# A change to a kernel

A Trainium2 kernel in Tile for eight cores. Each change is traced through the code before it is run; then its result is given, and at the end why.

## The reference

~~~python
import numpy as np
import jax
import jax.numpy as jnp
def _softmax(x, axis=-1):
    return jax.nn.softmax(x, axis=axis)
def _gelu(x):
    return jax.nn.gelu(x, approximate=True)
def _silu(x):
    return jax.nn.silu(x)
def _sigmoid(x):
    return jax.nn.sigmoid(x)
def _layernorm(x, axis=-1, eps=1e-5):
    m = jnp.mean(x, axis=axis, keepdims=True)
    v = jnp.var(x, axis=axis, keepdims=True)
    return (x - m) / jnp.sqrt(v + eps)
def _scatter_add(tgt, idx, src, axis=0):
    return tgt.at[idx].add(src)
def _segment_sum(src, seg, n):
    return jax.ops.segment_sum(src, seg, n)
kernel_name = 'mk_adj_resnorm_d2_adj_64_948a06'
def setup_float32(seed: int = 0):
    np.random.seed(seed)
    _w = jnp.asarray
    def _rec_inputs():
        import jax
        import jax.numpy as jnp
        _gk = jax.random.key(0)
        x = -0.006082 + 1.001 * jax.random.normal(jax.random.fold_in(_gk, 1), (128, 128, 64), jnp.float32)
        _w = (1.0 + jnp.arange(128, dtype=jnp.float32)) ** -0.5
        _w = _w / _w.mean()
        _pij = jnp.clip(0.0625 * _w[:, None] * _w[None, :], 0.0, 1.0)
        _a = jax.random.uniform(jax.random.fold_in(_gk, 2), (128, 128, 128)) < _pij
        _a = jnp.logical_or(_a, jnp.swapaxes(_a, -1, -2))
        _a = jnp.logical_or(_a, jnp.eye(128, dtype=bool))
        _af = _a.astype(jnp.float32)
        _af = _af * jax.random.uniform(jax.random.fold_in(_gk, 3), (128, 128, 128), jnp.float32, 0.05, 4.42607)
        adj = _af
        return x, adj
    x, adj = _rec_inputs()
    def _L0_gnn_setup():
        import jax, jax.numpy as jnp
        import numpy as np
        key = jax.random.key(0)
        ks = jax.random.split(key, 6)
        B, N, F, H, O = (2, 512, 64, 192, 64)
        x = jax.random.normal(ks[0], (B, N, F), dtype=jnp.float32)
        adj = jax.random.normal(ks[1], (B, N, N), dtype=jnp.float32)
        W1 = jax.random.normal(ks[2], (2 * F, H), dtype=jnp.float32) * (1.0 / np.sqrt(2 * F))
        b1 = jax.random.normal(ks[3], (H,), dtype=jnp.float32) * 0.02
        W2 = jax.random.normal(ks[4], (H, O), dtype=jnp.float32) * (1.0 / np.sqrt(H))
        b2 = jax.random.normal(ks[5], (O,), dtype=jnp.float32) * 0.02
        return {'x': x, 'adj': adj, 'W1': W1, 'b1': b1, 'W2': W2, 'b2': b2}
    _L0_gnn_all = _L0_gnn_setup()
    _L0_gnn_in = {k: v for k, v in _L0_gnn_all.items() if k in ('W1', 'b1', 'W2', 'b2', )}
    del _L0_gnn_all
    def _L1_gnn_setup():
        import jax, jax.numpy as jnp
        import numpy as np
        B, N, H = (4, 4096, 64)
        key = jax.random.key(0)
        ks = jax.random.split(key, 12)
        s = 1.0 / np.sqrt(H)
        h = jax.random.normal(ks[0], (B, N, H), dtype=jnp.float32)
        A = jax.random.uniform(ks[1], (B, N, N), dtype=jnp.float32)
        W1 = jax.random.normal(ks[2], (H, H), dtype=jnp.float32) * s
        b1 = jnp.zeros((H,), dtype=jnp.float32)
        W2 = jax.random.normal(ks[3], (H, H), dtype=jnp.float32) * s
        b2 = jnp.zeros((H,), dtype=jnp.float32)
        W_ih = jax.random.normal(ks[4], (3 * H, H), dtype=jnp.float32) * s
        b_ih = jnp.zeros((3 * H,), dtype=jnp.float32)
        W_hh = jax.random.normal(ks[5], (3 * H, H), dtype=jnp.float32) * s
        b_hh = jnp.zeros((3 * H,), dtype=jnp.float32)
        return {'h': h, 'A': A, 'W1': W1, 'b1': b1, 'W2': W2, 'b2': b2, 'W_ih': W_ih, 'b_ih': b_ih, 'W_hh': W_hh, 'b_hh': b_hh}
    _L1_gnn_all = _L1_gnn_setup()
    _L1_gnn_in = {k: v for k, v in _L1_gnn_all.items() if k in ('W1', 'b1', 'W2', 'b2', 'W_ih', 'b_ih', 'W_hh', 'b_hh', )}
    del _L1_gnn_all
    return {
        "x": x,
        "adj": adj,
        "L0_gnn_W1": _L0_gnn_in["W1"],
        "L0_gnn_b1": _L0_gnn_in["b1"],
        "L0_gnn_W2": _L0_gnn_in["W2"],
        "L0_gnn_b2": _L0_gnn_in["b2"],
        "L1_gnn_W1": _L1_gnn_in["W1"],
        "L1_gnn_b1": _L1_gnn_in["b1"],
        "L1_gnn_W2": _L1_gnn_in["W2"],
        "L1_gnn_b2": _L1_gnn_in["b2"],
        "L1_gnn_W_ih": _L1_gnn_in["W_ih"],
        "L1_gnn_b_ih": _L1_gnn_in["b_ih"],
        "L1_gnn_W_hh": _L1_gnn_in["W_hh"],
        "L1_gnn_b_hh": _L1_gnn_in["b_hh"],
    }
def reference_float32(x, adj, L0_gnn_W1, L0_gnn_b1, L0_gnn_W2, L0_gnn_b2, L1_gnn_W1, L1_gnn_b1, L1_gnn_W2, L1_gnn_b2, L1_gnn_W_ih, L1_gnn_b_ih, L1_gnn_W_hh, L1_gnn_b_hh):
    import jax
    import jax.numpy as jnp
    def _L0_gnn_ref(x, adj, W1, b1, W2, b2):
        import jax, jax.numpy as jnp
        import numpy as np
        F = x.shape[-1]
        mask = (adj > 0.0).astype(x.dtype)
        W1a, W1b = (W1[:F], W1[F:])
        xj_proj = x @ W1a
        diff = x[:, :, None, :] - x[:, None, :, :]
        h = jax.nn.relu(xj_proj[:, :, None, :] + diff @ W1b + b1)
        hm = jnp.einsum('bjkh,bjk->bjh', h, mask)
        deg = jnp.sum(mask, axis=-1)
        return hm @ W2 + deg[..., None] * b2
    def _L1_gnn_ref(h, A, W1, b1, W2, b2, W_ih, b_ih, W_hh, b_hh):
        import jax, jax.numpy as jnp
        import numpy as np
        B, N, H = (4, 4096, 64)
        m = jax.nn.relu(jnp.einsum('bnh,hk->bnk', h, W1) + b1)
        m = jax.nn.relu(jnp.einsum('bnh,hk->bnk', m, W2) + b2)
        msg = jax.nn.relu(jnp.einsum('bij,bjh->bih', A, m))
        gi = jnp.einsum('bnh,gh->bng', msg, W_ih) + b_ih
        gh = jnp.einsum('bnh,gh->bng', h, W_hh) + b_hh
        i_r, i_z, i_n = jnp.split(gi, 3, axis=-1)
        h_r, h_z, h_n = jnp.split(gh, 3, axis=-1)
        r = jax.nn.sigmoid(i_r + h_r)
        z = jax.nn.sigmoid(i_z + h_z)
        n = jnp.tanh(i_n + r * h_n)
        return (1.0 - z) * n + z * h
    x = _layernorm(x + _L0_gnn_ref(x, adj, L0_gnn_W1, L0_gnn_b1, L0_gnn_W2, L0_gnn_b2), axis=-1)
    x = _layernorm(x + _L1_gnn_ref(x, adj, L1_gnn_W1, L1_gnn_b1, L1_gnn_W2, L1_gnn_b2, L1_gnn_W_ih, L1_gnn_b_ih, L1_gnn_W_hh, L1_gnn_b_hh), axis=-1)
    return x
_drawn_inputs = setup_float32
def setup_float32(seed=0):
    import zlib
    import numpy as np
    out = dict(_drawn_inputs(seed))
    spreads = {'L1_gnn_b1': (0.0, 0.1),
     'L1_gnn_b2': (0.0, 0.1),
     'L1_gnn_b_ih': (0.0, 0.8),
     'L1_gnn_b_hh': (0.0, 0.8)}
    factors = {'L0_gnn_b1': 3.024}
    for name, (base, spread) in spreads.items():
        noise = np.random.default_rng([zlib.crc32(name.encode()), seed]).standard_normal(out[name].shape)
        drawn = base * np.exp(spread * noise) if base else spread * noise
        out[name] = jnp.asarray(drawn.astype(out[name].dtype))
    for name, factor in factors.items():
        out[name] = (out[name] * factor).astype(out[name].dtype)
    return out
def setup_inputs():
    return {k: jnp.asarray(v).astype(jnp.bfloat16) for k, v in setup_float32(0).items()}
def reference(**inputs):
    out = reference_float32(**{k: v.astype(jnp.float32) for k, v in inputs.items()})
    return jax.tree.map(lambda v: v.astype(jnp.bfloat16), out)
~~~

## The kernel

This version passes the check below.

~~~python
import concourse.bass as bass
from concourse import mybir
from concourse.masks import make_identity
from contextlib import ExitStack
from types import SimpleNamespace
F32 = mybir.dt.float32
BF = mybir.dt.bfloat16
ALU = mybir.AluOpType
ACTF = mybir.ActivationFunctionType
NB = 16
SIZES = (2, 4, 4, 4, 2)
STARTS = (0, 2, 6, 10, 14)
NG = len(SIZES)
BIAS = 0.8
GM = max(SIZES)
LSIZES = (2, 4, 4, 3, 2, 1)
LSTARTS = (0, 2, 6, 10, 13, 15)
NL = len(LSIZES)
PG = {STARTS[g] + q: (g, q) for g in range(NG) for q in range(SIZES[g])}
H = 192
S1N = 16
S2N = 8
V2 = 96
LIMIT = V2
MAGIC = 12582912.0
UO = (0, 2, 4, 1, 3, 5)
OFF = 255.0
MAXP = ((0, 0), (0, 1), (1, 0), (1, 1), (2, 0), (3, 0))
ORDER0 = tuple(("p", i, a) for i in range(4) for a in range(2)) + (("o", 0), ("o", 1), ("o", 2))
ORDER = (("p", 0, 0), ("p", 2, 1), ("p", 0, 1), ("o", 0), ("p", 1, 0), ("o", 1), ("p", 1, 1), ("o", 2), ("p", 2, 0), ("p", 3, 0), ("p", 3, 1))
class Clock:
    def __init__(self):
        self.t = {"PE": 0.0, "ACT": 0.0, "DVE": 0.0, "POOL": 0.0}
        self.w, self.r, self.psum, self.hist = {}, {}, set(), {}
        self.last = 0.0
    def lat(self, src, dst):
        return 0.06 if src == dst else 0.18
    def op(self, eng, out, ins, cost):
        start = self.t[eng]
        for k in ins + [out]:
            if k in self.w:
                f, e = self.w[k]
                if not (e == eng == "PE"):
                    start = max(start, f + self.lat(e, eng))
        if out in self.r:
            f, e = self.r[out]
            if e != eng:
                start = max(start, f + self.lat(e, eng))
        end = start + cost
        self.t[eng] = end
        self.w[out] = (end, eng)
        for k in ins:
            if k not in self.r or self.r[k][0] < end:
                self.r[k] = (end, eng)
        self.last = max(self.last, end)
    def psum_tile(self, name, key, bufs):
        h = self.hist.setdefault(key, [])
        if len(h) >= bufs:
            p = h[-bufs]
            self.w[name] = (max(self.w.get(p, (0, ""))[0], self.r.get(p, (0, ""))[0]), "PSUM")
        h.append(name)
        self.psum.add(name)
    def next_free(self, key, bufs):
        h = self.hist.get(key, [])
        if len(h) < bufs:
            return 0.0
        p = h[-bufs]
        return max(self.w.get(p, (0, ""))[0], self.r.get(p, (0, ""))[0]) + 0.18
class Engine:
    def __init__(self, ck, eng, name):
        self.ck, self.eng, self.name = ck, eng, name
    def cost(self, m, out, ins, kw):
        n = 1
        for d in out.shape[1:]:
            n *= d
        ck = self.ck
        onps = any(a.tensor.name in ck.psum for a in [out] + ins)
        if self.name == "PE":
            c = max(n, 64) * (0.833 if ck.t["PE"] < 9 else 0.513) / 1e3
            return c / 4 if out.tensor.name.startswith("hm") else c
        if self.name == "ACT":
            return (0.051 if onps else 0.12) + 0.833 * n / 1e3
        if self.name == "DVE":
            if m == "bn_stats":
                return 0.135
            sixteen = not onps and all(a.dtype == BF for a in [out] + ins if a.shape[1:] != (1,))
            rate = 1 if not sixteen else {"tensor_scalar": 4, "tensor_copy": 2, "tensor_tensor": 2, "memset": 2}.get(m, 1)
            return 0.068 + n / 0.96 / rate / 1e3
        if m == "memset":
            return 0.066 + 0.83 * n / 1e3
        op = kw.get("op")
        if op == ALU.pow:
            return 0.5 + 0.16 * (n - 1)
        if m == "tensor_scalar" and kw.get("op0") == ALU.is_equal:
            return 0.133 + 2.18 * n / 1e3
        return 0.133 + (0.83 if m == "tensor_copy" else 1.05) * n / 1e3
    def __getattr__(self, m):
        f = getattr(self.eng, m)
        def g(*a, **kw):
            res = f(*a, **kw)
            aps = [v for v in a if hasattr(v, "tensor")]
            out = kw.get("out", aps[0] if aps else None)
            ins = [v for v in aps if v is not out] + [v for k, v in kw.items() if k != "out" and hasattr(v, "tensor")]
            if out is not None:
                self.ck.op(self.name, out.tensor.name, [v.tensor.name for v in ins], self.cost(m, out, ins, kw))
            return res
        return g
def input_shard_spec():
    s = ("core_a", "core_b", "hbm")
    return {"x": (s, None, None), "adj": (s, None, None)}
def kernel(tc, ins, outs):
    nc = tc.nc
    x, adj, out = ins["x"], ins["adj"], outs[0]
    SUB, MUL, ADD, MAX = ALU.subtract, ALU.mult, ALU.add, ALU.max
    ck = Clock()
    PE, A, V, P = (Engine(ck, e, n) for e, n in ((nc.tensor, "PE"), (nc.scalar, "ACT"), (nc.vector, "DVE"), (nc.gpsimd, "POOL")))
    es0 = ExitStack()
    es = ExitStack()
    fin = es0.enter_context(tc.tile_pool(name="fin", bufs=1))
    pool = lambda name, bufs, **kw: es.enter_context(tc.tile_pool(name=name, bufs=bufs, **kw))
    cst = es0.enter_context(tc.tile_pool(name="cst", bufs=1))
    dram = es0.enter_context(tc.tile_pool(name="dram", bufs=1, space=bass.MemoryType.DRAM))
    E = SimpleNamespace()
    E.psD = pool("psD", 4, space=bass.MemoryType.PSUM)
    E.psH = pool("psH", 1, space=bass.MemoryType.PSUM)
    E.psM = pool("psM", 3, space=bass.MemoryType.PSUM)
    E.pq = pool("pq", 9)
    E.pxp = pool("pxp", 8)
    E.rp = pool("rp", 30)
    E.oh = pool("oh", 2)
    E.grp = pool("grp", 2)
    E.grl = pool("grl", 4)
    E.sm = pool("sm", 4)
    ms = es0.enter_context(ExitStack())
    ms.enter_context(tc.manual_schedule(engines={mybir.EngineType.PE, mybir.EngineType.Activation, mybir.EngineType.DVE, mybir.EngineType.Pool}))
    adjn = cst.tile([128, NB, 128], BF, name="adjn")
    xn = cst.tile([128, NB, 65], BF, name="xn")
    wt = cst.tile([65, 2, H], BF, name="wt")
    g0 = SIZES[0]
    warm = cst.tile([128, 1], F32, name="warm")
    V.memset(warm[:], 0.0)
    V.memset(xn[:, :, 64:65], 1.0)
    nc.sync.dma_start(out=adjn[:, 0:g0, :], in_=adj[0:g0].rearrange("b j k -> j b k"))
    nc.sync.dma_start(out=xn[:, 0:g0, 0:64], in_=x[0:g0].rearrange("b n f -> n b f"))
    nc.sync.dma_start(out=wt[0:64], in_=ins["L0_gnn_W1"].rearrange("(t f) h -> f t h", t=2))
    V.memset(wt[64:65, 1, :], 0.0)
    nc.sync.dma_start(out=wt[64:65, 0, :], in_=ins["L0_gnn_b1"][None, :])
    A.activation(out=warm[:], in_=warm[:], func=ACTF.Sigmoid)
    for a, e in ((2, 6), (6, NB)):
        nc.sync.dma_start(out=adjn[:, a:e, :], in_=adj[a:e].rearrange("b j k -> j b k"))
        nc.sync.dma_start(out=xn[:, a:e, 0:64], in_=x[a:e].rearrange("b n f -> n b f"))
    for v, t in ((adjn, 2.6), (xn, 2.9), (wt, 3.4)):
        ck.w[v[:].tensor.name] = (t, "DMA")
    ident = cst.tile([128, 128], BF, name="ident")
    make_identity(nc, ident[:])
    uinc = cst.tile([128, 128], BF, name="uinc")
    P.memset(uinc[:], 1.0)
    P.affine_select(out=uinc[:], in_=uinc[:], pattern=[[1, 128]], compare_op=ALU.is_ge, fill=0.0, base=0, channel_multiplier=-1)
    iov = cst.tile([128, V2], F32, name="iov")
    P.iota(iov[:], pattern=[[1, V2]], base=0, channel_multiplier=0, allow_small_or_imprecise_dtypes=True)
    ustr = cst.tile([128, 128], BF, name="ustr")
    V.tensor_tensor(out=ustr[:], in0=uinc[:], in1=ident[:], op=SUB)
    uoff = cst.tile([128, 128], BF, name="uoff")
    V.scalar_tensor_tensor(out=uoff[:], in0=ident[:], scalar=-OFF, in1=uinc[:], op0=MUL, op1=ADD)
    ones = cst.tile([128, 128], BF, name="ones")
    V.memset(ones[:], 1.0)
    offc = cst.tile([128, 1], F32, name="offc")
    V.memset(offc[:], OFF)
    w1 = cst.tile([65, 2, H], BF, name="w1")
    nident = cst.tile([128, 128], BF, name="nident")
    P.tensor_scalar(out=nident[:], in0=ident[:], scalar1=-1.0, scalar2=0.0, op0=MUL, op1=ADD)
    e1 = cst.tile([128, 4, 4, 32], BF, name="e1")
    for p in range(4):
        P.tensor_copy(out=e1[:, p], in_=nident[:, 32 * p:32 * p + 32][:, None, :].broadcast_to([128, 4, 32]))
    w2 = cst.tile([128, 2, 64], BF, name="w2")
    w2l = cst.tile([96, 2, 64], BF, name="w2l")
    b2bc = cst.tile([128, 64], BF, name="b2bc")
    g1 = cst.tile([65, 65], BF, name="g1")
    g2 = cst.tile([65, 64], BF, name="g2")
    wih = cst.tile([65, 192], BF, name="wih")
    whh = cst.tile([65, 192], BF, name="whh")
    stks = [cst.tile([65, GM, 128], BF, name=f"stk{i}") for i in range(2)]
    cofr = cst.tile([128, GM, V2], BF, name="cofr")
    b1n = cst.tile([128, 32], BF, name="b1n")
    b1p = cst.tile([128, 32], BF, name="b1p")
    b2s = cst.tile([128, 2, 32], BF, name="b2s")
    hsb = []
    for i in range(3):
        m = cst.tile([128, 2, 256], BF, name=f"hsb{i}")
        P.memset(m[:, :, H:], 0.0)
        hsb.append(m)
    x1s = []
    for i in range(2):
        t = cst.tile([128, GM, 65], BF, name=f"x1_{i}")
        V.memset(t[:, :, 64:65], 1.0)
        x1s.append(t)
    b2z = cst.tile([128, 32], BF, name="b2z")
    V.memset(b2z[:], 0.0)
    stall = cst.tile([128, 3, NB], F32, name="stall")
    live, sparse = [0], [True]
    tasks = []
    def need():
        while live[0] >= 3:
            yield
    def ptile(which, bufs, shape, dt, name, **kw):
        t = getattr(E, which).tile(shape, dt, name=name, **kw)
        if sparse[0]:
            ck.psum_tile(t[:].tensor.name, which, bufs)
        return t
    def ps(shape, dt, name):
        live[0] += 1
        return ptile("psM", 3, shape, dt, name, tag="m")
    def free():
        live[0] -= 1
    half = cst.tile([128, GM], F32, name="half")
    V.memset(half[:], -0.5)
    V.memset(cofr[:], 0.0)
    P.tensor_scalar(out=cofr[0:1], in0=iov[0:1][:, None, :].broadcast_to([1, GM, V2]), scalar1=float(S2N), scalar2=float(S1N), op0=MUL, op1=ADD)
    def late_constants():
        for t in stks:
            P.memset(t[64:65], 1.0)
        iv = lambda n: ident[:].rearrange("p (s v) -> p s v", v=n)
        f32_ = cst.tile([128, 2, 32], BF, name="f32_")
        P.tensor_tensor(out=f32_[:], in0=iv(32)[:, 0:2], in1=iv(32)[:, 2:4], op=ADD)
        P.tensor_tensor(out=b1p[:], in0=f32_[:, 0], in1=f32_[:, 1], op=ADD)
        P.tensor_scalar(out=b1n[:], in0=b1p[:], scalar1=-1.0, scalar2=0.0, op0=MUL, op1=ADD)
        P.memset(b2s[:], 0.0)
        for c in range(2):
            P.tensor_tensor(out=b2s[:, c, 16 * c:16 * c + 16], in0=b1p[:, 0:16], in1=b1p[:, 16:32], op=ADD)
        P.memset(w2[:], 0.0)
        P.memset(g1[:], 0.0)
        P.memset(g1[64:65, 64:65], 1.0)
        nc.sync.dma_start(out=w2[:, 0, :], in_=ins["L0_gnn_W2"][0:128, :])
        nc.sync.dma_start(out=w2[0:64, 1, :], in_=ins["L0_gnn_W2"][128:192, :])
        nc.sync.dma_start(out=w2l[:], in_=ins["L0_gnn_W2"].rearrange("(t p) h -> p t h", t=2))
        nc.sync.dma_start(out=b2bc[:], in_=ins["L0_gnn_b2"][None, :].broadcast_to([128, 64]))
        nc.sync.dma_start(out=g1[0:64, 0:64], in_=ins["L1_gnn_W1"][:, :])
        nc.sync.dma_start(out=g1[64:65, 0:64], in_=ins["L1_gnn_b1"][None, :])
        nc.sync.dma_start(out=g2[0:64], in_=ins["L1_gnn_W2"][:, :])
        nc.sync.dma_start(out=g2[64:65], in_=ins["L1_gnn_b2"][None, :])
        nc.sync.dma_start(out=wih[64:65, 0:64], in_=ins["L1_gnn_b_ih"][None, 128:192])
        nc.sync.dma_start(out=wih[64:65, 64:192], in_=ins["L1_gnn_b_ih"][None, 0:128])
        nc.sync.dma_start(out=whh[64:65, :], in_=ins["L1_gnn_b_hh"][None, :])
        wstk = cst.tile([96, 2, 128], BF, name="wstk")
        nc.sync.dma_start(out=wstk[:, :, 0:64], in_=ins["L1_gnn_W_ih"].rearrange("(t p) h -> p t h", t=2))
        nc.sync.dma_start(out=wstk[:, :, 64:128], in_=ins["L1_gnn_W_hh"].rearrange("(t p) h -> p t h", t=2))
        for _ in range(24):
            yield
        yield from need()
        pw = ps([128, 2, 96], BF, "pw")
        for t in range(2):
            PE.transpose(pw[:, t, :], wstk[:, t, :], ident[0:96, 0:96])
        yield
        yield
        pwf = pw[:].rearrange("p t g -> p (t g)")
        A.copy(wih[0:64, 64:192], pwf[0:64, 0:128])
        A.copy(wih[0:64, 0:64], pwf[0:64, 128:192])
        A.copy(whh[0:64, :], pwf[64:128, :])
        free()
        yield
    scr = [dram.tile([32, 4, H], BF, name=f"scr{b}") for b in range(NB)]
    outacc = fin.tile([128, NB, 64], BF, name="outacc")
    every = fin.tile([128, 8, NB, 64], BF, name="every")
    S2R, RDY = {}, {}
    S, RPN, AE, PX, HT, R = {}, {}, {}, {}, {}, {}
    AT, MT, S1, S2, AVT, NINV, MD = {}, {}, {}, {}, {}, {}, {}
    s1n, s2n = [0] * NG, [0] * NG
    flat = lambda t: t.rearrange("p a k -> p (a k)")
    def prep_p(g):
        G, b0 = SIZES[g], STARTS[g]
        yield from need()
        pt = ps([65, GM, 128], BF, "pt")
        for q in range(G):
            PE.transpose(pt[:, q, :], xn[:, b0 + q, :], ident[:])
        yield
        xt = E.grp.tile([65, GM, 128], BF, name="xtr")
        A.copy(xt[:, 0:G], pt[:, 0:G])
        free()
        yield
        if g == 0:
            V.scalar_tensor_tensor(out=w1[:, 0, :], in0=wt[:, 0, :], scalar=-1.0, in1=wt[:, 1, :], op0=MUL, op1=SUB)
            V.tensor_scalar(out=w1[:, 1, :], in0=wt[:, 1, :], scalar1=-1.0, scalar2=None, op0=MUL)
        else:
            yield
        for q in range(G):
            b = b0 + q
            yield from need()
            pp = ps([128, 2, H], F32, "pp")
            PE.matmul(flat(pp[:]), xt[:, q, :], flat(w1[:]), start=True, stop=True)
            yield
            s = E.pq.tile([128, 2, H], BF, name="s")
            A.copy(s[:], pp[:])
            free()
            S[b] = s
            if g > 0:
                nc.sync.dma_start(out=scr[b][:].rearrange("v p h -> p v h"), in_=s[:, 0, :])
                px = E.pxp.tile([128, 4, H], BF, name="px")
                nc.sync.dma_start(out=px[:], in_=scr[b][:].rearrange("v p h -> v (p h)")[None].broadcast_to([4, 32, 4 * H]))
                PX[b] = px
                ck.w[px[:].tensor.name] = (ck.t["ACT"] + 4.6, "DMA")
            yield
    def rpn(g):
        for q in range(SIZES[g]):
            b = STARTS[g] + q
            rp = E.pq.tile([128, H], BF, name="rp")
            A.activation(out=rp[:], in_=S[b][:, 0, :], func=ACTF.Relu, scale=NINV[g][:, q:q + 1])
            RPN[b] = rp
            yield
    def make_s1(g, r1):
        G = SIZES[g]
        s1 = E.oh.tile([128, GM * 4, S1N, 32], BF, name="s1")
        S1[g] = s1
        r1v = r1[:, 0:G].rearrange("p q (a v) -> p (q a) v", v=32)
        for s in range(S1N):
            V.tensor_scalar(out=s1[:, 0:G * 4, s, :], in0=r1v, scalar1=float(s + 1), scalar2=None, op0=ALU.is_equal)
            s1n[g] = s + 1
            if s % 2 == 1 or g > 0:
                yield
        if g > 0:
            md = E.grl.tile([128, GM, 128], BF, name="md")
            for a in range(2):
                thr = 4.0 * sum(m[1] == a for m in MAXP)
                V.tensor_scalar(out=md[:, 0:G, 64 * a:64 * a + 64], in0=r1[:, 0:G, 64 * a:64 * a + 64], scalar1=thr, scalar2=None, op0=ALU.is_le)
            MD[g] = md
        yield
    def make_s2(g, r2):
        G = SIZES[g]
        s2 = E.oh.tile([128, GM * 6, S2N, 16], BF, name="s2")
        S2[g] = s2
        if g == 0:
            r2v = r2[:, 0:G].rearrange("p q (t v) -> p (q t) v", v=16)
            for s in range(S2N):
                s2n[g] = s + 1
                V.tensor_scalar(out=s2[:, 0:G * 6, s, :], in0=r2v, scalar1=float(s + 1), scalar2=None, op0=ALU.is_equal)
                if s % 2 == 1:
                    yield
            return
        for q in range(0, G, 2):
            e = min(q + 2, G)
            r2v = r2[:, q:e].rearrange("p q (t v) -> p (q t) v", v=16)
            for s in range(S2N):
                P.tensor_scalar(out=s2[:, 6 * q:6 * e, s, :], in0=r2v, scalar1=float(s + 1), scalar2=None, op0=ALU.is_equal)
                yield
            for x_ in range(q, e):
                S2R[STARTS[g] + x_] = ck.w[s2[:].tensor.name][0] + 0.2
            yield
    def prep_a(g):
        G, b0 = SIZES[g], STARTS[g]
        yield from need()
        pa = ps([128, GM, 128], BF, "pa")
        for q in range(G):
            PE.transpose(pa[:, q, :], adjn[:, b0 + q, :], ident[:])
        yield
        at = E.grl.tile([128, GM, 128], BF, name="at")
        mt = E.grl.tile([128, GM, 128], BF, name="mt")
        if g == 0:
            V.tensor_scalar(out=mt[:, 0:G], in0=pa[:, 0:G], scalar1=0.0, scalar2=None, op0=ALU.is_gt)
        A.copy(at[:, 0:G], pa[:, 0:G])
        free()
        yield
        if g > 0:
            V.tensor_scalar(out=mt[:, 0:G], in0=at[:, 0:G], scalar1=0.0, scalar2=None, op0=ALU.is_gt)
            yield
        yield from need()
        pr = ps([128, GM, 128], F32, "pr")
        PE.matmul(flat(pr[:, 0:G]), uoff[:], flat(mt[:, 0:G]), start=True, stop=True)
        yield from need()
        dg = ps([128, GM], F32, "dg")
        for q in range(G):
            PE.matmul(dg[:, q:q + 1], mt[:, q, :], ones[:, 0:1], start=True, stop=True)
        yield
        r1 = E.grp.tile([128, GM, 128], BF, name="r1")
        A.activation(out=r1[:, 0:G], in_=pr[:, 0:G], func=ACTF.Identity, bias=offc[:])
        free()
        d16 = E.sm.tile([128, GM], F32, name="d16")
        V.tensor_scalar(out=d16[:, 0:G], in0=dg[:, 0:G], scalar1=float(S1N), scalar2=None, op0=SUB)
        free()
        yield
        c1 = E.sm.tile([128, GM], F32, name="c1")
        V.tensor_scalar(out=c1[:, 0:G], in0=d16[:, 0:G], scalar1=0.0, scalar2=(S2N - 1) / 2.0, op0=MAX, op1=ADD)
        if g > 0:
            yield
        V.tensor_scalar(out=c1[:, 0:G], in0=c1[:, 0:G], scalar1=1.0 / S2N, scalar2=MAGIC, op0=MUL, op1=ADD)
        if g > 0:
            yield
        cb = E.sm.tile([128, GM], BF, name="cb")
        V.tensor_scalar(out=cb[:, 0:G], in0=c1[:, 0:G], scalar1=MAGIC, scalar2=None, op0=SUB)
        if g > 0:
            yield
            yield
        yield from need()
        se = ps([128, 3, GM], F32, "se")
        PE.matmul(se[:, 0, 0:G], ustr[:], cb[:, 0:G], start=True, stop=True)
        PE.matmul(se[:, 1, 0:G], uinc[:], cb[:, 0:G], start=True, stop=True)
        PE.matmul(se[:, 2, 0:G], ones[:], cb[:, 0:G], start=True, stop=True)
        if g <= 1:
            tasks.append((g, make_s1(g, r1)))
        yield
        if g > 0:
            yield
        st = stall[:, :, b0:b0 + G]
        A.copy(st, se[:, :, 0:G])
        free()
        ni = E.sm.tile([128, GM], F32, name="ni")
        V.scalar_tensor_tensor(out=ni[:, 0:G], in0=cb[:, 0:G], scalar=-float(S2N), in1=d16[:, 0:G], op0=MUL, op1=ADD)
        NINV[g] = ni
        yield from need()
        pn = ps([128, GM, 128], BF, "pn")
        for q in range(G):
            PE.transpose(pn[:, q, :], r1[:, q, :], ident[:])
        yield
        a0 = E.grp.tile([128, GM, V2], BF, name="a0")
        a1 = E.grp.tile([128, GM, V2], BF, name="a1")
        ib = iov[:, None, :].broadcast_to([128, G, V2])
        V.tensor_tensor(out=a0[:, 0:G], in0=ib, in1=st[:, 0, :, None].broadcast_to([128, G, V2]), op=ALU.is_ge)
        r1n = E.grp.tile([128, GM, 128], BF, name="r1n")
        A.copy(r1n[:, 0:G], pn[:, 0:G])
        free()
        yield
        V.tensor_tensor(out=a1[:, 0:G], in0=ib, in1=st[:, 1, :, None].broadcast_to([128, G, V2]), op=ALU.is_ge)
        st8 = E.sm.tile([128, GM], BF, name="st8")
        V.tensor_scalar(out=st8[:, 0:G], in0=st[:, 0, :], scalar1=float(S2N), scalar2=None, op0=MUL)
        yield
        am = E.grl.tile([128, GM, V2], BF, name="am")
        V.tensor_tensor(out=am[:, 0:G], in0=a1[:, 0:G], in1=a0[:, 0:G], op=SUB)
        tasks.append((g, make_ae(g, am)))
        if g > 1:
            tasks.append((g, make_s1(g, r1)))
        yield
        if g > 0:
            yield
            yield
            yield
        yield from need()
        r2p = ps([128, GM, V2], F32, "r2p")
        PE.matmul(flat(r2p[:, 0:G]), ones[:], flat(cofr[:, 0:G]), start=True, stop=False, skip_group_check=True)
        for q in range(G):
            PE.matmul(r2p[:, q, :], r1n[:, q, :], am[:, q, :], start=False, stop=False, skip_group_check=True)
            PE.matmul(r2p[:, q, :], st8[:, q:q + 1].broadcast_to([128, 128]), am[:, q, :], start=False, stop=True, skip_group_check=True)
        yield
        r2 = E.grp.tile([128, GM, V2], BF, name="r2")
        A.mul(r2[:, 0:G], r2p[:, 0:G], -1.0)
        free()
        yield
        tasks.append((g if g == 0 else 90, make_s2(g, r2)))
        yield from need()
        pat = ps([V2, GM, 128], BF, "pat")
        for q in range(G):
            PE.transpose(pat[:, q, :], am[:, q, :], ident[:])
        yield
        avt = E.grl.tile([V2, GM, 128], BF, name="avt")
        A.mul(avt[:, 0:G], pat[:, 0:G], -1.0)
        free()
        AT[g], MT[g], AVT[g] = at, mt, avt
        yield
        while any(STARTS[g] + q not in S for q in range(G)):
            yield
        tasks.append((g, rpn(g)))
    def make_ae(g, am):
        for q in range(SIZES[g]):
            ae = E.pq.tile([128, 6, S2N, 16], BF, name="ae")
            P.tensor_copy(out=ae[:], in_=am[:, q, :].rearrange("p (u v) -> p u v", v=16)[:, :, None, :].broadcast_to([128, 6, S2N, 16]))
            AE[STARTS[g] + q] = ae
            yield
            yield
    def pair(b, g, q, o):
        kind, *o = o
        d = ptile("psD", 4, [128, 512], F32, "d")
        use_max = g > 0 and kind == "p" and tuple(o) in MAXP
        for i in range(2):
            dd = d[:, H * i:H * i + H]
            if kind == "p":
                p = 2 * o[1] + i
                lt = S1[g][:, 4 * q + p, 4 * o[0]:4 * o[0] + 4].rearrange("p s v -> p (s v)")
                if not use_max:
                    PE.matmul(dd, e1[:, p].rearrange("p s v -> p (s v)"), S[b][:, 0, :], start=True, stop=False)
                PE.matmul(dd, lt, S[b][:, 1, :], start=use_max, stop=True)
            else:
                u = UO[2 * o[0] + i]
                PE.matmul(dd, AE[b][:, u].rearrange("p s v -> p (s v)"), S[b][:, 0, :], start=True, stop=False)
                PE.matmul(dd, S2[g][:, 6 * q + u].rearrange("p s v -> p (s v)"), S[b][:, 1, :], start=False, stop=True)
        def evac():
            r = E.rp.tile([128, 2, H], BF, name="r")
            rf = r[:].rearrange("p a h -> p (a h)")
            if use_max:
                V.tensor_tensor(out=rf, in0=d[:, 0:2 * H], in1=PX[b][:, 2 * o[1]:2 * o[1] + 2].rearrange("p a h -> p (a h)"), op=ALU.min)
            elif g == 0 and max(ck.t["DVE"], ck.t["PE"] + 0.2) + 0.47 < max(ck.t["ACT"], ck.t["PE"] + 0.2) + 0.37:
                V.tensor_scalar(out=rf, in0=d[:, 0:2 * H], scalar1=0.0, scalar2=None, op0=MAX)
            else:
                A.activation(out=rf, in_=d[:, 0:2 * H], func=ACTF.Relu)
            R[b][(kind, *o)] = r
        return evac
    def finish(b, g, q):
        hm = ptile("psH", 1, [128, 2, H], F32, "hm")
        mm = lambda p, k, lt, rhs, st, sp: PE.matmul(hm[32 * p:32 * p + 32, k, :], lt, rhs, start=st, stop=sp, skip_group_check=True)
        for c in range(2):
            for k, u in enumerate(UO):
                p, cu = divmod(u, 2)
                if cu == c:
                    mm(p, 1, b2s[:, c, :], R[b][("o", k // 2)][:, k % 2, :], c == 0, c == 1)
            if c == 0:
                mm(3, 1, b2z[:], R[b][("o", 0)][:, 0, :], True, True)
        for c in range(4):
            for p in range(4):
                w = b1n if g > 0 and (c, p // 2) in MAXP else b1p
                mm(p, 0, w[:], R[b][("p", c, p // 2)][:, p % 2, :], c == 0, False)
        for p in range(4):
            mm(p, 0, nident[:, 32 * p:32 * p + 32], RPN[b][:], False, g == 0)
        if g > 0:
            for p in range(4):
                mm(p, 0, MD[g][:, q, 32 * p:32 * p + 32], S[b][:, 1, :], False, True)
        yield
        hs = hsb[b % 3]
        A.copy(hs[:, :, 0:H], hm[:])
        yield
        yield
        yield from need()
        ht = ps([128, 2, 128], F32, "ht")
        for hh in range(2):
            PE.matmul(ht[:, hh, :], hs[:, 0, 128 * hh:128 * hh + 128], ident[:], start=True, stop=False)
            PE.matmul(ht[:, hh, :], hs[0:V2, 1, 128 * hh:128 * hh + 128], AVT[g][:, q, :], start=False, stop=True)
        yield
        h = E.pq.tile([128, 2, 128], BF, name="h")
        A.copy(h[:], ht[:])
        free()
        HT[b] = h
        if b + 1 in LSTARTS or b == NB - 1:
            tasks.insert(0, (99, l1([l for l in range(NL) if LSTARTS[l] <= b][-1])))
        yield
    def finish_last(b, g, q):
        hm = ptile("psH", 1, [128, 2, H], F32, "hm")
        mm = lambda p, lt, rhs, st, sp: PE.matmul(hm[32 * p:32 * p + 32, 1, :], lt, rhs, start=st, stop=sp, skip_group_check=True)
        for c in range(2):
            for k, u in enumerate(UO):
                p, cu = divmod(u, 2)
                if cu == c:
                    mm(p, b2s[:, c, :], R[b][("o", k // 2)][:, k % 2, :], c == 0, c == 1)
        yield
        hs = hsb[b % 3]
        A.copy(hs[0:V2, 1, 0:H], hm[0:V2, 1, :])
        yield
        yield from need()
        ht = ps([96, 2, 128], F32, "ht")
        mt = lambda hh, cols, lt, rhs, **kw: PE.matmul(ht[:, hh, cols], lt[..., 96 * hh:96 * hh + 96], rhs, skip_group_check=True, **kw)
        every_ = slice(0, 128)
        for hh in range(2):
            mt(hh, every_, RPN[b][:], nident[:], start=hh == 0, stop=False)
            mt(hh, every_, S[b][:, 1, :], MD[g][:, q, :], start=False, stop=False)
        done = []
        def primary():
            for o in [o for o in R[b] if o[0] == "p" and o not in done]:
                done.append(o)
                for i in range(2):
                    p = 2 * o[2] + i
                    for hh in range(2):
                        mt(hh, slice(32 * p, 32 * p + 32), R[b][o][:, i, :], (b1n if o[1:] in MAXP else b1p)[:], start=False, stop=False)
        primary()
        while len(R[b]) < len(ORDER):
            yield
        yield
        for hh in range(2):
            mt(hh, every_, hs[0:V2, 1, :], AVT[g][:, q, :], start=False, stop=False)
        primary()
        yield
        h = E.pq.tile([96, 2, 128], BF, name="hl")
        A.copy(h[:], ht[:])
        free()
        HT[b] = h
        tasks.insert(0, (99, l1(NL - 1)))
        yield
    def layernorm(o, xi, G):
        mvt = E.sm.tile([128, GM, 2], F32, name="mvt")
        sts = []
        for q in range(G):
            st = E.sm.tile([128, 6], F32, name="bst")
            V.bn_stats(out=st[:], in_=xi[:, q, :])
            sts.append(st)
            if q == 1 and G > 2:
                for i in range(2):
                    V.bn_aggr(out=mvt[:, i, :], in_=sts[i][:])
                yield
        for i in range(2 if G > 2 else 0, G):
            V.bn_aggr(out=mvt[:, i, :], in_=sts[i][:])
        yield
        yield
        rs = E.sm.tile([128, GM], F32, name="rs")
        ve = E.sm.tile([128, GM], F32, name="ve")
        V.tensor_scalar(out=ve[:, 0:G], in0=mvt[:, 0:G, 1], scalar1=1e-5, scalar2=None, op0=ADD)
        P.tensor_tensor(out=rs[:, 0:G], in0=ve[:, 0:G], in1=half[:, 0:G], op=ALU.pow)
        xc = E.grp.tile([128, GM, 64], F32, name="xc")
        V.tensor_tensor(out=xc[:, 0:G], in0=xi[:, 0:G], in1=mvt[:, 0:G, 0:1].broadcast_to([128, G, 64]), op=SUB)
        yield
        yield
        yield
        yield
        yield
        V.tensor_tensor(out=o, in0=xc[:, 0:G], in1=rs[:, 0:G, None].broadcast_to([128, G, 64]), op=MUL)
        yield
    fsrc = cst.tile([128, 8], F32, name="fsrc")
    fall = cst.tile([128, 8, 8], F32, name="fall")
    fint = cst.tile([128, 2], mybir.dt.int32, name="fint")
    ecc = es.enter_context(ExitStack())
    cc = ecc.enter_context(tc.collective(replica_groups=[list(range(8))], shared_outs=[every[:], fall[0:1]], sems=NL + 1))
    def flag_send():
        fm = E.sm.tile([128, 1], F32, name="fm")
        V.reduce_max(out=fm[0:1], in_=stall[0:1, 2, :], axis=mybir.AxisListType.X)
        yield
        V.tensor_scalar(out=fsrc[0:1], in0=fm[0:1].broadcast_to([1, 8]), scalar1=float(LIMIT), scalar2=None, op0=ALU.is_gt)
        yield
        cc.remote_dma_broadcast_einops(fall[0:1], fsrc[0:1], remote_sem=cc.sems[NL], repeat="R p f -> S p R f")
        yield
    def flag_receive():
        cc.wait_inc(cc.sems[NL], 16, acquire=[fall[0:1]])
        yield
        fr = E.sm.tile([128, 1], F32, name="fr")
        V.reduce_max(out=fr[0:1], in_=fall[0:1].rearrange("p a b -> p (a b)"), axis=mybir.AxisListType.X)
        yield
        V.tensor_copy(out=fint[0:1, 0:1], in_=fr[0:1])
        yield
    def send(g):
        sl = slice(LSTARTS[g], LSTARTS[g] + LSIZES[g])
        ck.t["POOL"] += 0.85
        cc.remote_dma_broadcast_einops(every[:, :, sl, :].rearrange("p r b f -> p r (b f)"), outacc[:, sl, :].rearrange("p b f -> p (b f)"), remote_sem=cc.sems[g], repeat="R p f -> S p R f")
    def receive(g):
        sl = slice(LSTARTS[g], LSTARTS[g] + LSIZES[g])
        cc.wait_inc(cc.sems[g], 16, acquire=[every[:, :, sl, :]])
        for b in range(LSTARTS[g], LSTARTS[g] + LSIZES[g]):
            nc.sync.dma_start(out=out.rearrange("(r b) p f -> p r b f", r=8)[:, :, b, :], in_=every[:, :, b, :])
    def l1(g):
        G, b0 = LSIZES[g], LSTARTS[g]
        yield from need()
        zp = ps([128, GM, 64], F32, "zp")
        for q in range(G):
            b = b0 + q
            w = w2l if sparse[0] and b == NB - 1 else w2
            PE.matmul(zp[:, q, :], HT[b][:, 0, :], w[:, 0, :], start=True, stop=False)
            PE.matmul(zp[:, q, :], HT[b][:, 1, :], w[:, 1, :], start=False, stop=False)
            PE.matmul(zp[:, q, :], MT[PG[b][0]][:, PG[b][1], :], b2bc[:], start=False, stop=True)
        yield
        xr = E.grp.tile([128, GM, 64], F32, name="xr")
        V.tensor_tensor(out=xr[:, 0:G], in0=zp[:, 0:G], in1=xn[:, b0:b0 + G, 0:64], op=ADD)
        free()
        yield
        x1 = x1s[g % 2]
        yield from layernorm(x1[:, 0:G, 0:64], xr, G)
        yield
        yield
        yield from need()
        xt = ps([65, GM, 128], BF, "xt")
        for q in range(G):
            PE.transpose(xt[:, q, :], x1[:, q, :], ident[:])
        yield
        x1t = E.grp.tile([65, GM, 128], BF, name="x1t")
        A.copy(x1t[:, 0:G], xt[:, 0:G])
        stk = stks[g % 2]
        free()
        yield
        yield
        yield from need()
        m1p = ps([65, GM * 128], F32, "m1p")
        PE.matmul(m1p[:, 0:G * 128], g1[:], flat(x1t[:, 0:G]), start=True, stop=True)
        yield
        m1 = E.grp.tile([65, GM, 128], BF, name="m1")
        A.activation(out=flat(m1[:, 0:G]), in_=m1p[:, 0:G * 128], func=ACTF.Relu)
        free()
        yield
        yield
        yield from need()
        m2p = ps([128, GM, 64], F32, "m2p")
        for q in range(G):
            PE.matmul(m2p[:, q, :], m1[:, q, :], g2[:], start=True, stop=True)
        yield
        m2 = E.grp.tile([128, GM, 64], BF, name="m2")
        A.activation(out=m2[:, 0:G], in_=m2p[:, 0:G], func=ACTF.Relu)
        free()
        yield
        yield
        yield from need()
        msp = ps([64, GM, 128], F32, "msp")
        for q in range(G):
            PE.matmul(msp[:, q, :], m2[:, q, :], AT[PG[b0 + q][0]][:, PG[b0 + q][1], :], start=True, stop=True)
        yield
        A.activation(out=stk[0:64, 0:G], in_=msp[:, 0:G], func=ACTF.Relu)
        free()
        yield
        yield
        rz = E.grp.tile([128, GM, 128], BF, name="rz")
        nn = E.grp.tile([128, GM, 64], BF, name="nn")
        c1 = E.grp.tile([128, GM, 64], BF, name="gc1")
        c2 = E.grp.tile([128, GM, 64], BF, name="gc2")
        def gate(hh):
            n = min(2, G - 2 * hh)
            yield from need()
            gp = ps([128, 2, 256], F32, "gp")
            for u in range(n):
                PE.matmul(gp[:, u, 64:256], x1t[:, 2 * hh + u, :], whh[:], start=u == 0, stop=False, skip_group_check=True)
            for u in range(n):
                PE.matmul(gp[:, u, 0:192], stk[:, 2 * hh + u, :], wih[:], start=False, stop=True, skip_group_check=True)
            sl = slice(2 * hh, 2 * hh + n)
            yield
            A.activation(out=rz[:, sl, :], in_=gp[:, 0:n, 64:192], func=ACTF.Sigmoid)
            yield
            t1 = E.grp.tile([128, 2, 64], F32, name="t1")
            V.tensor_tensor(out=t1[:, 0:n], in0=gp[:, 0:n, 192:256], in1=rz[:, sl, 0:64], op=MUL)
            yield
            V.tensor_tensor(out=t1[:, 0:n], in0=gp[:, 0:n, 0:64], in1=t1[:, 0:n], op=ADD)
            free()
            yield
            A.activation(out=nn[:, sl, :], in_=t1[:, 0:n], func=ACTF.Tanh)
            yield
        gates = [gate(hh) for hh in range((G + 1) // 2)]
        k = 0
        while gates:
            gates = [x_ for x_ in gates if next(x_, 1) is None]
            k += 1
            if k == 4:
                V.tensor_scalar(out=c2[:, 0:G], in0=rz[:, 0:G, 64:128], scalar1=-1.0, scalar2=1.0, op0=MUL, op1=ADD)
                V.scalar_tensor_tensor(out=c1[:, 0:G], in0=rz[:, 0:G, 64:128], scalar=1.0, in1=x1[:, 0:G, 0:64], op0=ADD, op1=MUL)
            if gates:
                yield
        t4 = E.grp.tile([128, GM, 64], F32, name="t4")
        V.tensor_tensor(out=c2[:, 0:G], in0=nn[:, 0:G], in1=c2[:, 0:G], op=MUL)
        yield
        V.tensor_tensor(out=t4[:, 0:G], in0=c2[:, 0:G], in1=c1[:, 0:G], op=ADD)
        yield
        yield from layernorm(outacc[:, b0:b0 + G, :], t4, G)
        if sparse[0]:
            send(g)
            if g > 0 and g < NL - 1:
                receive(g - 1)
        yield
    def dense():
        with ExitStack() as ds:
            dp = lambda name, bufs, **kw: ds.enter_context(tc.tile_pool(name="dn_" + name, bufs=bufs, **kw))
            E.psH = dp("psH", 2, space=bass.MemoryType.PSUM)
            E.psM = dp("psM", 3, space=bass.MemoryType.PSUM)
            one, two, E.pq, E.grp, E.sm = dp("one", 1), dp("two", 2), dp("pq", 5), dp("grp", 2), dp("sm", 4)
            z = one.tile([128, 128, 32], BF, name="z")
            V.memset(z[:], 0.0)
            dscr = [dram.tile([128, H], BF, name=f"dscr{b}") for b in range(NB)]
            for g in range(NG):
                G, b0 = SIZES[g], STARTS[g]
                pa = E.psM.tile([128, GM, 128], BF, name="pa", tag="m")
                for q in range(G):
                    PE.transpose(pa[:, q, :], adjn[:, b0 + q, :], ident[:])
                AT[g] = E.grp.tile([128, GM, 128], BF, name="at")
                A.copy(AT[g][:, 0:G], pa[:, 0:G])
                MT[g] = E.grp.tile([128, GM, 128], BF, name="mt")
                V.tensor_scalar(out=MT[g][:, 0:G], in0=AT[g][:, 0:G], scalar1=0.0, scalar2=None, op0=ALU.is_gt)
                pt = E.psM.tile([65, GM, 128], BF, name="pt", tag="m")
                for q in range(G):
                    PE.transpose(pt[:, q, :], xn[:, b0 + q, :], ident[:])
                xt = E.grp.tile([65, GM, 128], BF, name="xtr")
                A.copy(xt[:, 0:G], pt[:, 0:G])
                for q in range(G):
                    b = b0 + q
                    mt = MT[g][:, q, :]
                    pp = E.psM.tile([128, 2, H], F32, name="pp", tag="m")
                    PE.matmul(flat(pp[:]), xt[:, q, :], flat(w1[:]), start=True, stop=True)
                    sq = two.tile([128, 2, H], BF, name="sq")
                    A.copy(sq[:], pp[:])
                    nc.sync.dma_start(out=dscr[b][:], in_=sq[:, 0, :])
                    for a in range(4):
                        zo = z[:, 32 * a:32 * a + 32, :].rearrange("p j c -> p (j c)")[:, 0:1024:33]
                        V.tensor_scalar(out=zo, in0=mt[:, 32 * a:32 * a + 32], scalar1=-1.0, scalar2=None, op0=MUL)
                    hm = E.psH.tile([128, H], F32, name="hm")
                    for a in range(4):
                        PE.matmul(hm[32 * a:32 * a + 32, :], mt[:, 32 * a:32 * a + 32], sq[:, 1, :], start=True, stop=False, skip_group_check=True)
                    for a in range(4):
                        pb = two.tile([128, 32, H], BF, name="pb")
                        nc.sync.dma_start(out=pb[:], in_=dscr[b][32 * a:32 * a + 32, :][None].broadcast_to([128, 32, H]))
                        V.tensor_tensor(out=pb[:], in0=pb[:], in1=sq[:, 1:2, :].broadcast_to([128, 32, H]), op=ALU.min)
                        for i in range(32):
                            PE.matmul(hm[32 * a:32 * a + 32, :], z[:, 32 * a + i, :], pb[:, i, :], start=False, stop=i == 31, skip_group_check=True)
                    hs = two.tile([128, 256], BF, name="hs")
                    V.memset(hs[:, H:], 0.0)
                    A.copy(hs[:, 0:H], hm[:])
                    ht = E.psM.tile([128, 2, 128], F32, name="ht", tag="m")
                    for hh in range(2):
                        PE.matmul(ht[:, hh, :], hs[:, 128 * hh:128 * hh + 128], ident[:], start=True, stop=True)
                    HT[b] = E.pq.tile([128, 2, 128], BF, name="h")
                    A.copy(HT[b][:], ht[:])
                    if b + 1 in LSTARTS or b == NB - 1:
                        for _ in l1([l for l in range(NL) if LSTARTS[l] <= b][-1]):
                            pass
            with tc.collective(replica_groups=[list(range(8))], shared_outs=[every[:]], sems=1) as dc:
                dc.remote_dma_broadcast_einops(every[:].rearrange("p r b f -> p r (b f)"), outacc[:].rearrange("p b f -> p (b f)"), remote_sem=dc.sems[0], repeat="R p f -> S p R f")
                dc.wait_inc(dc.sems[0], 16, acquire=[every[:]])
            for b in range(NB):
                nc.sync.dma_start(out=out.rearrange("(r b) p f -> p r b f", r=8)[:, :, b, :], in_=every[:, :, b, :])
    def step(upto=99):
        for t in list(tasks):
            if t[0] <= upto and t in tasks and next(t[1], 1) is not None:
                tasks.remove(t)
    def choose(b, g, q, left):
        now = max(ck.t["PE"], ck.next_free("psD", 4))
        def made(o):
            if g == 0:
                return b in S and s1n[0] >= 4 * o[1] + 4 if o[0] == "p" else s2n[0] == S2N and b in AE
            return o[0] == "p" or b in S2R and b in AE
        def wait(o):
            if o[0] == "p" or g == 0:
                return 0.0
            return max(S2R[b], ck.w[AE[b][:].tensor.name][0] + 0.2)
        c = [o for o in left if made(o)]
        if not c:
            return None
        ready = [o for o in c if wait(o) <= now] or [min(c, key=wait)]
        if g == 0:
            return ready[0]
        busy = {True: ck.t["DVE"] - now, False: ck.t["ACT"] - now}
        mx = lambda o: o[0] == "p" and o[1:] in MAXP
        o = ready[0]
        if busy[mx(o)] > BIAS and busy[not mx(o)] < busy[mx(o)] - 0.4:
            return ([p for p in ready if mx(p) != mx(o)] or ready)[0]
        return o
    def run(key):
        while any(t[0] <= key for t in tasks):
            step(key)
    tasks += [(0, prep_a(0)), (0, prep_p(0))]
    pending = None
    evs = []
    for g in range(NG):
        if g == 0:
            while s1n[0] < 4:
                step()
            tasks.append((1, late_constants()))
        if g == NG - 1:
            tasks.append((99, flag_send()))
        if g + 1 < NG:
            tasks += [(g + 1, prep_a(g + 1)), (g + 1, prep_p(g + 1))]
        for q in range(SIZES[g]):
            b = STARTS[g] + q
            R[b] = {}
            left = list(ORDER0 if g == 0 else ORDER)
            for j in range(len(ORDER)):
                o = choose(b, g, q, left)
                while o is None:
                    step(0 if g == 0 else 99)
                    o = choose(b, g, q, left)
                left.remove(o)
                ev = pair(b, g, q, o)
                if b == NB - 1 and j == 8:
                    tasks.insert(0, (98, finish_last(b, g, q)))
                if b == NB - 1 and j == 8:
                    tasks.append((99, flag_receive()))
                if j == 3 and pending is not None:
                    tasks.insert(0, (98, finish(*pending)))
                step()
                if g == 0:
                    step(1)
                ev()
            pending = (b, g, q)
        run(g + 1)
    ms.close()
    run(99)
    flag = nc.values_load(fint[0:1, 0:1], min_val=0, max_val=1)
    for g in range(NL - 2, NL):
        receive(g)
    es.close()
    with tc.If(flag > 0):
        sparse[0] = False
        dense()
    es0.close()
~~~

## The check

Each version is built for the chip and then run in the instruction-level simulator with its race detector on. The run must end, and the outputs must be finite and agree with the reference within bounds. A version can fail by a data race, a semaphore race, a deadlock, NaN or inf, wrong values, a read of memory that it has not written, or a refusal by the build. The simulator fills memory that was never written with NaN and refuses most reads of bytes that still belong to an earlier tile. Tile gives a tile its slot at its first write; tiles of one tag take their slots in the order in which the code first writes them, while other ready work may be reordered; a deadlock over slots is found when the kernel is built.

## Change 1, to the kernel above

~~~diff
--- before.py
+++ after.py
@@ -200,18 +200,21 @@
     live, sparse = [0], [True]
     tasks = []
     def need():
-        while live[0] >= 3:
+        while live[0] >= 3 and not own[0]:
             yield
     def ptile(which, bufs, shape, dt, name, **kw):
         t = getattr(E, which).tile(shape, dt, name=name, **kw)
         if sparse[0]:
             ck.psum_tile(t[:].tensor.name, which, bufs)
         return t
+    own = [False]
     def ps(shape, dt, name):
+        if own[0]:
+            return E.psD.tile(shape, dt, name=name, tag="d")
         live[0] += 1
         return ptile("psM", 3, shape, dt, name, tag="m")
     def free():
-        live[0] -= 1
+        live[0] -= not own[0]
     half = cst.tile([128, GM], F32, name="half")
     V.memset(half[:], -0.5)
     V.memset(cofr[:], 0.0)
@@ -465,7 +468,7 @@
             yield
     def pair(b, g, q, o):
         kind, *o = o
-        d = ptile("psD", 4, [128, 512], F32, "d")
+        d = ptile("psD", 4, [128, 512], F32, "d", tag="d")
         use_max = g > 0 and kind == "p" and tuple(o) in MAXP
         for i in range(2):
             dd = d[:, H * i:H * i + H]
@@ -566,7 +569,6 @@
         A.copy(h[:], ht[:])
         free()
         HT[b] = h
-        tasks.insert(0, (99, l1(NL - 1)))
         yield
     def layernorm(o, xi, G):
         mvt = E.sm.tile([128, GM, 2], F32, name="mvt")
@@ -841,7 +843,8 @@
                 left.remove(o)
                 ev = pair(b, g, q, o)
                 if b == NB - 1 and j == 8:
-                    tasks.insert(0, (98, finish_last(b, g, q)))
+                    last = (98, finish_last(b, g, q))
+                    tasks.insert(0, last)
                 if b == NB - 1 and j == 8:
                     tasks.append((99, flag_receive()))
                 if j == 3 and pending is not None:
@@ -853,6 +856,12 @@
             pending = (b, g, q)
         run(g + 1)
     ms.close()
+    for _ in last[1]:
+        pass
+    own[0] = True
+    for _ in l1(NL - 1):
+        pass
+    own[0] = False
     run(99)
     flag = nc.values_load(fint[0:1, 0:1], min_val=0, max_val=1)
     for g in range(NL - 2, NL):
~~~

### Trace

1. Hunks in order.
 - `need()` stops blocking while `own[0]` is set. `ps` then hands out `E.psD` tiles under tag "d" instead of `psM` tag "m", and `free()` then subtracts 0.
 - `pair` names tag "d" explicitly (4 slots of one bank).
 - `finish_last` no longer queues `l1(NL - 1)`.
 - The `finish_last` task is kept in `last`.
 - After `ms.close()`, `last[1]` is run to its end. Then `l1(5)` is run to its end with `own` set, and only then `run(99)`.

2. PSUM space and tag. The pools stay at 4 + 1 + 3 = 8 banks. The default tag of `d` was already its name, so `tag="d"` alters nothing. The new users of "d" in `l1(5)` are zp, xt, m1p, m2p, msp and gp. The largest is gp, [128, 2, 256] F32 = 2048 bytes, one bank. m1p is [65, 512] F32, also 2048 bytes. Each fits, and every operand goes to the same engine as before.

3. Does the counter stay balanced? The drained `l1(5)` calls `ps` and `free` only while `own[0]` is True, so it leaves `live` unmoved. `finish_last` takes its ht with `own[0]` False and frees it before `own[0] = True`. Balanced.

4. Can `for _ in last[1]: pass` spin for ever? It could in `need()` if three psM tiles were live, or in `while len(R[b]) < len(ORDER)`.
 - `finish_last` goes in at b=15, j=8. Its first trip (j=8) writes hm, the second (j=9) copies hs, and the third (j=10) passes `need()` and takes ht.
 - The third trip then yields because R has 10 entries. The `ev()` of j=10 makes it 11, so the later loop leaves that `while`.
 - Live psM tiles at j=10 come from `l1(3)` and `l1(4)`, counted in the next step, and are below three.
 No spin.

5. Where do `l1(3)` and `l1(4)` stand when `l1(5)` is run?
 - `finish(12)` is inserted at b=13, j=3. Its trips are: j=3 hm, j=4 copy, j=5 yield, j=6 ht, j=7 h and `tasks.insert(0, (99, l1(3)))`.
 - `step` walks `list(tasks)`, so `l1(3)` has its first trip at b=13, j=8.
 - Trips available: 3 in b=13, 11 in b=14 and 11 in b=15, so 25. `run(4)` and `run(5)` call `step(key)` with `t[0] <= upto`, which excludes key 99.
 - `choose` steps only when no pair is made. For g>0 a "p" pair is always made, and the o pairs of g=4 were prepared during g=3. Extra trips are therefore unlikely.
 - `l1(4)` comes from `finish(14)` and starts at b=15, j=8, so it has 3 trips.

6. The 25 trips of `l1(3)` (G=3) by hand.
 - 1 zp, 2 xr. Layernorm: 3 (q=0, 1), 4 (q=2), 5 yield, 6 rs/xc, 7-10 yields, 11 writes `x1[:, 0:G, 0:64]`. 12 and 13 are yields.
 - 14 xt, 15 x1t, 16 yield, 17 m1p, 18 m1, 19 yield, 20 m2p, 21 m2, 22 yield, 23 msp.
 - 24 writes `stk[0:64, 0:G]`, 25 yield.
 - Trip 26 would issue `PE.matmul(gp[:, u, 0:192], stk[:, 2 * hh + u, :], wih[:], ...)`. Trip 29 (k == 4) would issue c1, reading `x1[:, 0:G, 0:64]`.
 After j=10, `l1(3)` has written x1 and stk, and has not yet issued the gate matmuls or c1.

7. Which x1 and stk are these? `x1 = x1s[g % 2]` and `stk = stks[g % 2]`. For g=3 the index is 1, and for g=5 it is also 1. These are fixed `cst` tiles, with no slot rotation.
 - `l1(5)` runs whole before `run(99)` resumes `l1(3)`. With G=1 its layernorm writes `x1s[1][:, 0:1, 0:64]`, and its msp activation writes `stks[1][0:64, 0:1]`, both from batch 15.
 - `l1(3)` then resumes. Its gate for hh=0, u=0 reads `stk[:, 0, :]`, now the message of batch 15. Its c1 for q=0 reads `x1[:, 0]`, now the x1 of batch 15. Its x1t is still that of batch 10.

8. Does anything order the reads of `l1(3)` before those writes? Tile derives its dependencies from the order in which the code issues instructions. The reads are issued after the writes of `l1(5)`, so they wait for them and see the new bytes. That is an ordered overwrite: no race, no NaN and no stale-slot read. Before the change `l1(5)` was queued only after `finish_last` and stepped beside `l1(3)`. Its x1 write then came some ten trips later, after trip 29 of `l1(3)`.

9. How large is the error? Batch 10 on every core mixes `i_*` and the `(1 + z) * x1` term of batch 15 with the `h_*` gates of batch 10, followed by a layernorm. That is a full wrong 128 x 64 block, one of 16, and far past rounding. Should a few extra trips occur, trip 26 could precede the overwrite of stk, but c1 would still need four extra trips to be spared.

10. Rotating tags. `x1t`, `m1`, `rz`, `gc1` and the like have 2 slots in `grp`. First-write order becomes `l1(2)`, `l1(3)`, `l1(5)`, `l1(4)`. `l1(5)` takes the slot after `l1(3)`'s. `l1(4)` then needs the slot of `l1(3)`, whose last reads are issued some 22 trips ahead of it. `xr` of `l1(4)` is live while `l1(5)` takes the other slot; the `xr` of `l1(3)` was last read at trip 6. `mvt` has 4 slots and at most a few are live. No cycle appears.

11. Semaphores. `send(5)` is now issued before `send(3)` and `send(4)`, but each uses its own `cc.sems[g]`, waited on once for 16. `receive(4)` and `receive(5)` stay after `run(99)`. Distinct semaphores and disjoint slices of `every` close this.

12. Weighing. PSUM, the counter, slots and semaphores hold. The fixed tiles `x1s[1]` and `stks[1]` are overwritten by batch 15 before group 3 has issued its last reads of them, in the issue order itself, so on every schedule. The forecast is finite but wrong values in batch 10 of each core.

Verdict before the run: it gives wrong values (chance of passing: 4 in 100).

### Result

The version gave wrong values.

~~~text
AssertionError: relative error 2.563620e-01 > 2e-2
assert 0.2563620123924437 < 0.02
~~~

## Trying a fix

Step 7 found it. The message's relative error 2.563620e-01 against 2e-2 fits one mixed-up block of 16 per core: `l1(5)` rewrites `x1s[1]` and `stks[1]` before `l1(3)` reads them. With `l1(4)` also open, three sets are needed, picked by `g % 3`.

~~~diff
--- before.py
+++ after.py
@@ -180,5 +180,5 @@
     wih = cst.tile([65, 192], BF, name="wih")
     whh = cst.tile([65, 192], BF, name="whh")
-    stks = [cst.tile([65, GM, 128], BF, name=f"stk{i}") for i in range(2)]
+    stks = [cst.tile([65, GM, 128], BF, name=f"stk{i}") for i in range(3)]
     cofr = cst.tile([128, GM, V2], BF, name="cofr")
     b1n = cst.tile([128, 32], BF, name="b1n")
@@ -191,5 +191,5 @@
         hsb.append(m)
     x1s = []
-    for i in range(2):
+    for i in range(3):
         t = cst.tile([128, GM, 65], BF, name=f"x1_{i}")
         V.memset(t[:, :, 64:65], 1.0)
@@ -644,5 +644,5 @@
         free()
         yield
-        x1 = x1s[g % 2]
+        x1 = x1s[g % 3]
         yield from layernorm(x1[:, 0:G, 0:64], xr, G)
         yield
@@ -655,5 +655,5 @@
         x1t = E.grp.tile([65, GM, 128], BF, name="x1t")
         A.copy(x1t[:, 0:G], xt[:, 0:G])
-        stk = stks[g % 2]
+        stk = stks[g % 3]
         free()
         yield
~~~

Groups 3, 4 and 5 now use sets 0, 1 and 2. Group 2, the earlier user of set 2, has about 58 trips and needs about 45. Both new tiles get their row or column of ones from the existing loops. They add 1544 bytes per partition to roughly 203000 of about 212,800. The extra memsets shift the `Clock` slightly. Slots and semaphores keep their order, so a hidden second fault is the main doubt. Chance of passing: 90 in 100.

The patched version passed the check.

The pass confirms that separate sets close the overwrite. The patched version was not run on a chip. It cures the fault, keeps the early drain of `l1(5)` and gives up 1544 bytes of tile data per partition, before padding. "three sets are needed" is false for this issue order: `l1(4)` writes `x1` at its trip 10, after the drain, so set 0 was free. "before `l1(3)` reads them" is too wide for `x1`, which it had already transposed at trip 14.

## Why change 1 failed

Tile takes dependencies from the order in which the code issues instructions, so a fixed tile written early by a drained generator is an ordered overwrite and no race is reported. Before the change only spacing protected the shared index: in steps of `run(99)`, `c1` of `l1(3)` came at step 4 and the `x1` write of `l1(5)` at step 13. A chip would compute the same wrong block, since the program itself orders it (not run).

The trace in hindsight. Step 7 decided it, on the trip count of step 6, which recounts correctly.

Step 10 is false in part. It says of "`x1t`, `m1`, `rz`, `gc1` and the like" that "First-write order becomes `l1(2)`, `l1(3)`, `l1(5)`, `l1(4)`". That holds for `x1t` and `m1`. For `rz` and `gc1` the order is `l1(2)`, `l1(5)`, `l1(3)`, `l1(4)`, because `l1(3)` first writes them at trips 27 and 29, after `l1(5)` has been drained. Its "some 22 trips ahead" is the lead of `l1(3)` over `l1(4)` and not the gap at the slot: `l1(3)` last reads `x1t` at trip 26, step 1 of `run(99)`, and `l1(4)` writes its own at trip 14, step 11, so the gap is 10 steps.

Step 5 rests on an uncounted claim that the o pairs of g=4 were ready. Neither the failing run nor the patched version ended in a deadlock, so the slot doubt of step 10 is settled for these builds. No second fault showed.

To carry over. When one generator out of several interleaved ones is drained early, list the fixed tiles it picks by an index such as `g % 2`. Count whether the unfinished generator with the same index has issued its last read of them.
